# A change to a kernel

A Trainium2 kernel in Tile for eight cores. Each change is traced through the code before it is run; then its result is given, and at the end why.

## The inputs

From the reference program:

~~~python
kernel_name = 'mk_xattn_seq_d2_seqx_r8_a01c1d'
~~~

The reference program's inputs, by name, type and shape, before any split over the cores:

~~~text
x: bfloat16 [2, 512, 128]
ctx_768: bfloat16 [2, 154, 96]
L0_xattn_Wq: bfloat16 [128, 128]
L0_xattn_bq: bfloat16 [128]
L0_xattn_Wk: bfloat16 [96, 128]
L0_xattn_bk: bfloat16 [128]
L0_xattn_Wv: bfloat16 [96, 128]
L0_xattn_bv: bfloat16 [128]
L0_xattn_Wo: bfloat16 [128, 128]
L0_xattn_bo: bfloat16 [128]
L0_xattn_ln_g: bfloat16 [128]
L0_xattn_ln_b: bfloat16 [128]
L0_xattn_W1: bfloat16 [128, 512]
L0_xattn_b1: bfloat16 [512]
L0_xattn_W2: bfloat16 [512, 128]
L0_xattn_b2: bfloat16 [128]
L1_xattn_Wq1: bfloat16 [128, 1024]
L1_xattn_Wk1: bfloat16 [128, 1024]
L1_xattn_Wv1: bfloat16 [128, 1024]
L1_xattn_Wo1: bfloat16 [1024, 128]
L1_xattn_bo1: bfloat16 [128]
L1_xattn_Wq2: bfloat16 [128, 1024]
L1_xattn_Wk2: bfloat16 [96, 1024]
L1_xattn_Wv2: bfloat16 [96, 1024]
L1_xattn_Wo2: bfloat16 [1024, 128]
L1_xattn_bo2: bfloat16 [128]
L1_xattn_Wp: bfloat16 [128, 1024]
L1_xattn_bp: bfloat16 [1024]
L1_xattn_Wf: bfloat16 [512, 128]
L1_xattn_bf: bfloat16 [128]
L1_xattn_g1: bfloat16 [128]
L1_xattn_b1: bfloat16 [128]
L1_xattn_g2: bfloat16 [128]
L1_xattn_b2: bfloat16 [128]
L1_xattn_g3: bfloat16 [128]
L1_xattn_b3: bfloat16 [128]
~~~

## The kernel

This version passes the check below. Parts that the changes do not touch are left out, as marked.

~~~python
import numpy as np
import ml_dtypes
from concourse import mybir
import concourse.bass as bass
AF = mybir.ActivationFunctionType
OP = mybir.AluOpType
BF = mybir.dt.bfloat16
F32 = mybir.dt.float32
P = 128
SAFE_LO, SAFE_HI = 1e-30, 1e30
EXPSET = "natural_log_exp_and_others"
GELUSET = "gelu_and_others"
def input_shard_spec():
    return {
        "x": ("core_a", ("core_b", "hbm"), None),
        "ctx_768": ("core_a", None, None),
        "L1_xattn_Wq1": (None, ("core_a", "core_b", "hbm")),
        "L1_xattn_Wk1": (None, ("core_a", "core_b", "hbm")),
        "L1_xattn_Wq2": (None, ("core_b", "hbm")),
        "L1_xattn_Wk2": (None, ("core_b", "hbm")),
        "L1_xattn_Wv2": (None, ("core_b", "hbm")),
    }
def _consts():
    p = np.arange(P)
    bd = (p[:, None] // 32 == p[None, :] // 32).astype(np.float32)
    h = np.arange(16)
    live = (p[:, None] % 32 < 26)
    m0 = ((p[:, None] // 32 == h[None, :] // 4) & live).astype(np.float32)
    m2 = ((p[:, None] // 32 == h[None, :] % 4) & live).astype(np.float32)
    mj = ((p[:, None] // 8) % 4 == np.arange(4)[None, :]).astype(np.float32)
    hm = (p[:, None] // 8 == h[None, :]).astype(np.float32)
    return np.concatenate([bd, m0, m2, mj, hm], axis=1).astype(ml_dtypes.bfloat16)
def _ind4():
    ind4 = np.zeros((4, 4, P))
    for c in range(4):
        ind4[c, c] = 1
    return ind4.reshape(4, 512).astype(ml_dtypes.bfloat16)
def kernel(tc, ins, outs):
    nc = tc.nc
    out = outs[0]
    L0 = lambda n: ins["L0_xattn_" + n]
    L1 = lambda n: ins["L1_xattn_" + n]
    groups = [list(range(8))]
    ppid = nc.tensor.partition_id()
    slot0 = nc.tensor.snap((ppid // 4) * 4)
    slotv = nc.vector.snap((nc.vector.partition_id() // 4) * 4)
    slotp = nc.gpsimd.snap((nc.gpsimd.partition_id() // 4) * 4)
    ctab = nc.inline_tensor(_consts(), name="ctab")
    itab = nc.inline_tensor(_ind4(), name="itab")
    with (
        tc.sbuf_pool(name="w", bufs=1) as wp,
        tc.sbuf_pool(name="a", bufs=1) as ap,
        tc.sbuf_pool(name="d", bufs=2) as dp,
        tc.sbuf_pool(name="e", bufs=8) as ep,
        tc.sbuf_pool(name="f", bufs=1) as fp,
        tc.psum_pool(name="pm", bufs=2) as pm,
        tc.psum_pool(name="po", bufs=2) as po,
        tc.psum_pool(name="pss", bufs=2) as pss,
    ):
        def after(inst, first):
            tc.add_manual_dep(inst.ins, first.ins.name,
                              mybir.DependencyInfo(mybir.DependencyClass.NoSync, mybir.DependencyReason.DATA),
                              reason="order")
        def wt(name, shape, src, eng):
            t = wp.tile(shape, BF, name=name)
            last[0] = eng.dma_start(out=t[:], in_=src)
            if eng is nc.gpsimd:
                after(last[0], idi)
            return t
        last = [None]
        def row(src, n=1):
            return src[:].rearrange("(a f) -> a f", a=n)
        zero = wp.tile([P, 8], BF, name="zero")
        seen = wp.tile([P, 2, 8], BF, name="seen")
        nc.vector.memset(zero[:], 0.0)
        zf = wp.tile([P, P], BF, name="zf")
        nc.vector.memset(zf[:], 0.0)
        def fill(t, n, prev):
            for _ in range(n):
                if t.dtype == BF:
                    m = nc.tensor.transpose(t, zf[:], zf[:])
                else:
                    m = nc.tensor.matmul(t, lhsT=zf[:], rhs=zf[:], start=True, stop=True)
                if prev is not None:
                    after(m, prev)
            return m
        seent = pm.tile([P, P], F32, tag="m", name="seenp")
        seenp = seent[0:1, 0:1]
        sni = nc.tensor.matmul(seenp, lhsT=zero[:, 0:1], rhs=zero[:, bass.ds(slot0, 1)], start=True, stop=True)
        ident_t = wp.tile([P, P], BF, name="ident")
# ... lines 91 to 93 left out
        vc = wp.tile([P, len(vlist)], BF, name="vc")
        bqd = nc.gpsimd.dma_start(out=vc[:, 0:1], in_=L0("bq")[:].rearrange("(p a) -> p a", a=1))
        idi = nc.gpsimd.affine_select(out=ident_t[:], in_=ident_t[:], compare_op=OP.not_equal, fill=1.0, base=0,
                                      pattern=[[-1, P]], channel_multiplier=1)
        ident = ident_t[:]
        after(idi, bqd)
        col = {(n, f is L0): i for i, (n, f) in enumerate(vlist)}
        rows = wp.tile([1, 5, P], BF, name="rows")
        rlist = [("bo", L0), ("b2", L0), ("bo1", L1), ("bo2", L1), ("bf", L1)]
        roff = {n: i for i, (n, f) in enumerate(rlist)}
        def vload(n, f, eng):
            i = col[(n, f is L0)]
            last[0] = eng.dma_start(out=vc[:, i:i + 1], in_=f(n)[:].rearrange("(p a) -> p a", a=1))
            if eng is nc.gpsimd:
                after(last[0], idi)
        def rload(n, f, eng):
            last[0] = eng.dma_start(out=rows[:, roff[n], :], in_=row(f(n)))
        sp, act, gp = nc.sync, nc.scalar, nc.gpsimd
        cx = wt("cx", [77, 2, 96], ins["ctx_768"][0].rearrange("(p two) f -> p two f", two=2), sp)
# ... lines 113 to 115 left out
        cst = wt("cst", [P, 180], ctab[:, :], sp)
        tables = {"last": nc.scalar.preload_act_table_set(EXPSET)}
        after(tables["last"], last[0])
        vload("bv", L0, gp)
        after(last[0], idi)
        wv0 = wt("wv0", [96, P], L0("Wv")[:, :], sp)
        wk2 = wt("wk2", [96, 256], L1("Wk2")[:, :], sp)
        wv2 = wt("wv2", [96, 256], L1("Wv2")[:, :], sp)
        rload("bo", L0, gp)
        after(last[0], idi)
        wo0 = wt("wo0", [P, P], L0("Wo")[:, :], gp)
        vload("ln_g", L0, gp)
        vload("ln_b", L0, gp)
        b1r = wt("b1r", [4, P], row(L0("b1"), 4), gp)
        ind4 = wt("ind4", [4, 512], itab[:, :], gp)
        gpl = last[0]
        vload("g1", L1, sp)
        wq2 = wt("wq2", [P, 256], L1("Wq2")[:, :], sp)
# ... lines 134 to 157 left out
        ones = wp.tile([1, P], BF, name="ones")
        onesc = wp.tile([P, 1], BF, name="onesc")
        nc.vector.memset(onesc[:], 1.0)
        nc.vector.memset(ones[:], 1.0)
        eps = wp.tile([P, 1], F32, name="eps")
        nc.vector.memset(eps[:], 1e-5)
        mhalf = wp.tile([P, 1], F32, name="mhalf")
        nc.vector.memset(mhalf[:], -0.5)
        v0m = ap.tile([P, 16, 9], BF, name="v0m")
        v0l = ap.tile([P, 16, 9], BF, name="v0l")
        vo = ap.tile([P, 16, 65], BF, name="vo")
        ctxT = ap.tile([96, 160], BF, name="ctxT")
        KM, KL, VM, VL, XW = 0, 512, 640, 900, 965
        xco = ap.tile([P, XW], BF, name="xco")
# ... lines 172 to 176 left out
        nc.vector.memset(vlo[:, 64:65], 1.0)
        nc.vector.memset(vo[:, :, 64:65], 1.0)
        def misc(shape, dt=F32, nm="m"):
            return pm.tile(shape, dt, tag="m", name=nm)
        def rowbias(ps, n, start, stop):
            nc.tensor.matmul(ps, lhsT=ones[:, 0:ps.shape[0]], rhs=rows[:, roff[n], :], start=start, stop=stop)
        def c_(n, l0=False):
            i = col[(n, l0)]
            return vc[:, i:i + 1]
        nc.vector.tensor_copy(seen[:, 0, 0:1], zero[:, bass.ds(slotv, 1)])
        after(nc.gpsimd.tensor_copy(seen[:, 1, 0:1], zero[:, bass.ds(slotp, 1)]), gpl)
        fill(seent[:], 9, sni)
        tcx = misc([96, 2, 80], BF, nm="tcx")
        for i in range(2):
            tci = nc.tensor.transpose(tcx[:, i, 0:77], cx[:, i, :], ident[0:77, 0:77])
        nc.vector.tensor_copy(ctxT[:, 0:154].rearrange("p (a b) -> p a b", a=2), tcx[:, :, 0:77])
        tx = misc([P, P], BF, nm="tx")
        fill(tx[:], 1, tci)
        txi = nc.tensor.transpose(tx[:], x0[:], ident)
        xT = ap.tile([P, P], BF, name="xT")
        xti = nc.vector.tensor_copy(xT[:], tx[:])
        ctxl4 = ap.tile([96, 4, 32], BF, name="ctxl4")
        ctxL = ctxl4[:].rearrange("p a b -> p (a b)")
        kpl = po.tile([P, P], F32, tag="o", name="kpl")
        kpm = po.tile([P, P], F32, tag="o", name="kpm")
        fill(kpl[:], 1, txi)
        nc.tensor.matmul(kpl[:], lhsT=wk0[:], rhs=ctxT[:, 128:160].unsqueeze(1).broadcast_to([96, 4, 32]),
                         start=True, stop=True)
        kpi = nc.tensor.matmul(kpm[:], lhsT=wk0[:], rhs=ctxT[:, 0:128], start=True, stop=True)
        qps = [pss.tile([P, P], F32, tag="s", name="qps") for _ in range(2)]
        for t in qps:
            qpi = nc.tensor.matmul(t[:], lhsT=wq0[:], rhs=xT[:], start=True, stop=True)
        k0m = ap.tile([P, P], BF, name="k0m")
        k0l = ap.tile([P, P], BF, name="k0l")
        bqm = ap.tile([P, 1], F32, name="bqm")
        mjf = ap.tile([P, 1], F32, name="mjf")
# ... lines 213 to 215 left out
        after(bqi, mji)
        nc.scalar.copy(k0m[:], kpm[:])
        qb = [ap.tile([P, 3, P], BF, name="qb0"), ap.tile([P, 1, P], BF, name="qb1")]
        qbi = nc.vector.scalar_tensor_tensor(qb[0][:], in0=qps[0][:].unsqueeze(1).broadcast_to([P, 3, P]), scalar=c_("bq", True),
# ... lines 220 to 222 left out
        after(kli, qbi)
        nc.scalar.activation(qb[1][:, 0, :], qps[1][:], AF.Identity, bias=bqm[:], scale=mjf[:])
        sc0 = float(8 ** -0.5)
        el = ap.tile([P, 512], BF, name="el")
        e0 = ap.tile([P, 4, 512], BF, name="e0")
        part = (slice(0, 3), slice(3, 4))
        vps = misc([P, 2, P], nm="vps")
        fi = fill(vps[:, 0, :], 8, qpi)
        def scores0(gq, prev):
            s = pss.tile([P, 2, 4, P], F32, tag="s", name="s")
            for b in range(2):
                for u in range(2):
                    g = gq * 2 + u
                    s0i = nc.tensor.matmul(s[:, u, part[b], :], lhsT=k0m[32 * g:32 * g + 32, :], rhs=qb[b][32 * g:32 * g + 32, :, :],
                                           start=True, stop=True, tile_position=(32 * g, 0))
                    after(s0i, prev)
            tables["last"] = nc.scalar.activation(e0[:, 2 * gq:2 * gq + 2, :].rearrange("p u f -> p (u f)"),
                                                  s[:].rearrange("p u b f -> p (u b f)"), AF.Exp, scale=sc0)
            return s0i
        s0i = scores0(0, fi)
        sl = po.tile([P, 4, P], F32, tag="o", name="sl")
        for b in range(2):
            sli = nc.tensor.matmul(sl[:, part[b], :], lhsT=k0l[:], rhs=qb[b][:], start=True, stop=True)
            after(sli, s0i)
        nc.scalar.activation(el[:], sl[:].rearrange("p a b -> p (a b)"), AF.Exp, scale=sc0)
        s0i = scores0(1, sli)
        for t, v in ((ctxl4[:], ctxT[:, 128:160].unsqueeze(1).broadcast_to([96, 4, 32])), (v0l[:, :, 8:9], m0.unsqueeze(2))):
# ... lines 250 to 255 left out
        k2 = ap.tile([P, 2, 160], BF, name="k2")
# ... lines 257 to 262 left out
        v2p = [nc.tensor.matmul(t[:, 0], lhsT=ctxT[:, 0:128], rhs=wv2[:], start=True, stop=True),
               nc.tensor.matmul(t[:, 1], lhsT=ctxL, rhs=wv2[:], start=True, stop=True)]
        acts = [nc.scalar.copy(vmo[:, :, 0:64], t[:, 0])]
        for j in range(4):
            js = slice(32 * j, 32 * j + 32)
            acts.append(nc.scalar.copy(vlo[js, 0:64], t[js, 1, j, :]))
        wT = ap.tile([P, 4, P], BF, name="wT")
        def wturn(a, ws, pe=None, dve=None):
            t = misc([P, 2, P], BF, nm="wTp")
            for i, w in enumerate(ws):
                tr = nc.tensor.transpose(t[:, i, :], w, ident)
                if pe is not None:
                    after(tr, pe)
            ev = (nc.vector.tensor_copy if dve is not None else nc.scalar.copy)(wT[:, a:a + 2, :], t[:])
            if dve is None:
                acts.append(ev)
            if dve is not None:
                after(ev, dve)
            return tr
        wk1g = wp.tile([P, P], BF, name="wk1g")
        nc.gpsimd.tensor_scalar(wk1g[:], wk1[:], scalar1=c_("g1"), scalar2=None, op0=OP.mult)
        w1g = wp.tile([P, 512], BF, name="w1g")
        nc.gpsimd.tensor_scalar(w1g[:], w1[:], scalar1=c_("ln_g", True), scalar2=None, op0=OP.mult)
        wt2 = wturn(2, (wq2[:, 0:P], wq2[:, P:2 * P]))
        for a in acts:
            after(a, tables["last"])
            tables["last"] = a
        identf = wp.tile([P, P], F32, name="identf")
        after(nc.vector.tensor_copy(identf[:], ident), kli)
        o0 = po.tile([P, 16, 9], F32, tag="o", name="o0")
        fill(o0[:].rearrange("p a b -> p (a b)")[:, 0:P], 7, k2i)
        terms = [(e0, h, h) for h in range(8)] + [(el, j, slice(j, 16, 4)) for j in range(4)] + [(e0, h, h) for h in range(8, 16)]
        o0i = None
        for n, (t, k, h) in enumerate(terms):
            prev = o0i
            lhsT = el[:, k * P:(k + 1) * P] if t is el else e0[:, k // 4, (k % 4) * P:(k % 4 + 1) * P]
            o0i = nc.tensor.matmul(o0[:, h, :], lhsT=lhsT, rhs=(v0l if t is el else v0m)[:, h, :],
                                   start=(n == 0), stop=(n == len(terms) - 1), skip_group_check=True)
            if prev is not None:
                after(o0i, prev)
            if n == 11:
# ... lines 304 to 307 left out
        rall = ap.tile([P, 48, 1], F32, name="rall")
        r0 = rall[:, 0:16]
        nc.vector.reciprocal(r0, o0[:, :, 8:9])
        a0 = ap.tile([P, P], BF, name="a0")
        nc.vector.tensor_tensor(a0[:].rearrange("p (h d) -> p h d", h=16), o0[:, :, 0:8],
                                r0.broadcast_to([P, 16, 8]), op=OP.mult)
        hpst = [pss.tile([P, 8, P], F32, tag="s", name="hps") for _ in range(2)]
        hbi = o0i
        for hps, ks in zip(hpst, ((0, 1), (1, 4))):
            hb = [nc.tensor.matmul(hps[:, 0:ks[1] - ks[0], :], lhsT=b1r[:], rhs=ind4[:, P * ks[0]:P * ks[1]], start=True, stop=False,
                                   skip_group_check=True)]
            for k in range(*ks):
                hb.append(nc.tensor.matmul(hps[:, k - ks[0], :], lhsT=w1[:, k * P:(k + 1) * P], rhs=c_("ln_b", True).broadcast_to([P, P]),
                                           start=False, stop=False, skip_group_check=True))
            for m in hb:
# ... lines 323 to 327 left out
        aT = ap.tile([P, P], BF, name="aT")
        ati = nc.vector.tensor_scalar(aT[:], ta[:], scalar1=c_("bv", True), scalar2=None, op0=OP.add)
        ops = po.tile([P, P], F32, tag="o", name="ops")
        rowbias(ops[:], "bo", True, False)
        opi = nc.tensor.matmul(ops[:], lhsT=aT[:], rhs=wo0[:], start=False, stop=True)
        wturn(0, (wq1[:], wk1g[:]), tai, ati)
        dve_last, zti = [None], [None]
        hti, mvi, hni, tpi = [None], [None], [None], [None]
        def layernorm_T(src, gname, bname, l0, tag, then_gelu, keep=None, mid=None, tp=None, z=None, hold=None, root=None):
            st = dp.tile([P, 6], F32, name="st", tag="st")
            mv = dp.tile([P, 2], F32, name="mv", tag="mv")
            nc.vector.bn_stats(st[:], src)
            mvi[0] = nc.vector.bn_aggr(mv[:], st[:])
            lv = dp.tile([P, 1], F32, name="lv", tag="lv")
            rs = dp.tile([P, 1], F32, name="rs", tag="rs")
            if root is not None:
                dve_last[0] = nc.vector.tensor_scalar(lv[:], mv[:, 1:2], scalar1=1e-5, scalar2=None, op0=OP.add)
                root.tensor_tensor(rs[:], lv[:], mhalf[:], op=OP.pow)
            else:
                ln = nc.scalar.activation(lv[:], mv[:, 1:2], AF.Ln, bias=eps[:])
                ex = nc.scalar.activation(rs[:], lv[:], AF.Exp, scale=-0.5)
            if tables and root is None:
                after(ln, tables["last"])
                tables["last"] = ex
                if then_gelu:
                    tables["last"] = nc.scalar.preload_act_table_set(GELUSET)
                    after(tables["last"], ex)
            if keep is not None:
                kpi_ = nc.vector.tensor_copy(keep, src)
                after(kpi_, mvi[0] if root is None else dve_last[0])
                src = keep
                dve_last[0] = kpi_
            if mid is not None:
                mid()
            hn = dp.tile([P, P], BF, name="hn", tag="hn")
            if hold is not None:
                hold = dve_last[0]
            hni[0] = nc.vector.tensor_scalar(hn[:], src, scalar1=mv[:, 0:1], scalar2=rs[:], op0=OP.subtract, op1=OP.mult)
            if hold is not None:
                after(hni[0], hold)
            if tp is None:
                tp = misc([P, P], BF, nm="tp")
            tpi[0] = nc.tensor.transpose(tp[:], hn[:], ident)
            if z is not None:
                zti[0] = nc.vector.tensor_copy(z, tp[:])
                if gname is None:
                    hti[0] = zti[0]
                    return None
            hT = ap.tile([P, P], BF, name="hT" + tag)
            hti[0] = nc.vector.tensor_scalar(hT[:], tp[:], scalar1=c_(gname, l0), scalar2=c_(bname, l0),
                                             op0=OP.mult, op1=OP.add)
            return hT
        fps = po.tile([P, P], F32, tag="o", name="fps")
        xo = ap.tile([P, P], F32, name="xo")
        fpi = [None]
        def residual0():
            after(nc.vector.tensor_tensor(xo[:], ops[:], x0[:], op=OP.add), mvi[0])
            rowbias(fps[:], "b2", True, False)
            fpi[0] = nc.tensor.matmul(fps[:], lhsT=identf[:], rhs=xo[:], start=False, stop=False)
        mps = []
        for u in range(2):
# ... lines 389 to 391 left out
            after(mpi, opi)
            mps.append(t)
        fill(hpst[0][:, 4, :], 9, mpi)
        zT0 = ap.tile([P, P], BF, name="zT0")
        layernorm_T(ops[:], None, None, True, "0", True, None, residual0, None, zT0[:])
        mo = ap.tile([P, 2 * P], BF, name="mo")
        for u in range(2):
            after(nc.vector.tensor_copy(mo[:, u * P:(u + 1) * P], mps[u][:]), mvi[0])
        mall = ap.tile([P, 8, 2 * P], BF, name="mall")
        with tc.collective(replica_groups=groups, shared_outs=[mall[:]], sems=1) as cc:
            (recv,) = cc.sems
            cc.remote_dma_broadcast_einops(mall[:], mo[:], remote_sem=recv, repeat="R p f -> S p R f")
            cc.wait_inc(recv, 16, acquire=[mall[:]])
        tp1 = misc([P, P], BF, nm="tp")
        fill(tp1[:], 4, tpi[0])
        hg = ap.tile([P, 4, P], BF, name="hg")
        for k in range(4):
            hmm = nc.tensor.matmul(hpst[k > 0][:, k - (k > 0), :], lhsT=w1g[:, k * P:(k + 1) * P], rhs=zT0[:], start=False,
                                   stop=(k in (0, 3)), skip_group_check=True)
        for a, b in ((0, 1), (1, 3), (3, 4)):
            gl = nc.scalar.activation(hg[:, a:b, :], hpst[a > 0][:, a - (a > 0):b - (a > 0), :], AF.Gelu)
            after(gl, tables["last"])
            tables["last"] = gl
        tables["last"] = nc.scalar.preload_act_table_set(EXPSET)
        after(tables["last"], gl)
        fill(tp1[:], 5, hmm)
        for c in range(4):
            f4 = nc.tensor.matmul(fps[:], lhsT=hg[:, c, :], rhs=w2[:, c, :], start=False, stop=(c == 3))
        x1 = ap.tile([P, P], F32, name="x1")
        fill(tp1[:], 18, f4)
        zT = ap.tile([P, P], BF, name="zT")
        xnT = layernorm_T(fps[:], "g1", "b1", False, "1", False, x1[:], None, tp1, zT[:], root=nc.gpsimd)
        gT = ap.tile([P, 16, P], BF, name="gT")
        gmm = [None]
        def dchain(inst):
            if dve_last[0] is not None:
                after(inst, dve_last[0])
            dve_last[0] = inst
        def gproj(g):
            t = pm.tile([P, 4, P], F32, tag="m", name="gps") if g % 2 == 0 else po.tile([P, 4, P], F32, tag="o", name="gps")
            if g == 0:
                fill(t[:, 0, :], 5, tpi[0])
            for i in range(4):
                h = 4 * g + i
                gmm[0] = nc.tensor.matmul(t[:, i, :], lhsT=mall[:, h // 2, (h % 2) * P:(h % 2 + 1) * P], rhs=xnT[:],
                                          start=True, stop=True)
                if g > 1:
                    after(gmm[0], smm[0])
            if g != 1:
                dchain(nc.vector.tensor_copy(gT[:, 4 * g:4 * g + 4, :], t[:]))
            else:
                nc.scalar.copy(gT[:, 4 * g:4 * g + 4, :], t[:])
        gproj(0)
        gproj(1)
        for b in range(2):
            t = pm.tile([P, 8, 64], F32, tag="m", name="vp") if b == 0 else po.tile([P, 8, 64], F32, tag="o", name="vp")
            vpi = nc.tensor.matmul(t[:], lhsT=xnT[:], rhs=wv1[:, 512 * b:512 * b + 512], start=True, stop=True)
            after(vpi, gmm[0])
            if b == 0:
                voi = nc.vector.tensor_copy(vo[:, 0:8, 0:64], t[:])
            else:
                nc.scalar.copy(vo[:, 8:16, 0:64], t[:])
        wpg = wp.tile([P, 1024], BF, name="wpg")
        dve_last[0] = voi
        dchain(nc.vector.tensor_scalar(wpg[:], wpp[:], scalar1=c_("g3"), scalar2=None, op0=OP.mult))
        xall = ap.tile([P, 8, P], BF, name="xall")
        va = [ap.tile([P, 8, 260], BF, name="va%d" % g) for g in range(4)]
        xka = ap.tile([P, 8, VM], BF, name="xka")
        xva = ap.tile([P, 8, XW - VM], BF, name="xva")
        own = [vo[:, 4 * g:4 * g + 4, :].rearrange("p a d -> p (a d)") for g in range(4)]
        xg = ap.tile([P, 8, P], BF, name="xg")
        cg = ap.tile([96, 8, 160], BF, name="cg")
        moves = [(xall, zT[:])] + list(zip(va, own)) + [(xka, xco[:, 0:VM]), (xva, xco[:, VM:XW]), (xg, x0[:]), (cg, ctxT[:])]
        vx = [ap.tile([P, 4, 260], BF, name="vx%d" % g) for g in range(4)]
        def take(g):
            dchain(nc.vector.tensor_copy(vx[g][:], va[g][:, bass.ds(slotv, 4), :]))
        cct = tc.collective(replica_groups=groups, shared_outs=[m[0][:] for m in moves], sems=len(moves) - 1)
        cc = cct.__enter__()
        def send(k):
            cc.remote_dma_broadcast_einops(moves[k][0][:], moves[k][1], remote_sem=cc.sems[min(k, 7)], repeat="R p f -> S p R f")
        def recv_(k):
            cc.wait_inc(cc.sems[k], 16, acquire=[moves[k][0][:]])
        send(0)
        recv_(0)
        for k in range(1, 5):
            send(k)
        recv_(1)
        def xslot(c):
            return xall[:, bass.ds(slot0 + c, 1), :].rearrange("p a f -> p (a f)")
        on = ap.tile([P, 16, 64], BF, name="on")
        oT = ap.tile([P, 8, P], BF, name="oT")
        def vslot(c, g, i):
            return vx[g][:, c, 65 * i:65 * i + 65]
        pe_last = [None]
        def chain(inst):
            if pe_last[0] is not None:
                after(inst, pe_last[0])
            pe_last[0] = inst
        def achain(inst):
            after(inst, tables["last"])
            tables["last"] = inst
        def norm(ops_, g, base, on, late=None):
            r = rall[:, base + 4 * g:base + 4 * g + 4]
            dchain(nc.vector.reciprocal(r, ops_[:, :, 64:65]))
            if late is not None:
                late.append((ops_, r, g))
                return
            dchain(nc.vector.tensor_tensor(on[:, 4 * g:4 * g + 4, :], ops_[:, :, 0:64], r.broadcast_to([P, 4, 64]), op=OP.mult))
        def turn(g, on, oT, tag="m", n=0):
            t = {"m": pm, "s": pss, "o": po}[tag].tile([P, 2, P], BF, tag=tag, name="oTp") if isinstance(tag, str) else tag
            if n:
                pe_last[0] = fill(t[:, 0, :], n, pe_last[0])
            for i in range(2):
                chain(nc.tensor.transpose(t[:, i, :], on[:, 4 * g + 2 * i:4 * g + 2 * i + 2, :].rearrange("p a d -> p (a d)"), ident))
            return oT[:, 2 * g:2 * g + 2, :], t[:]
        def evac(d, s, eng):
            if eng == "d":
                dchain(nc.vector.tensor_copy(d, s))
            else:
                achain(nc.scalar.copy(d, s))
        def proj(g, oT, wo, y):
            for i in range(2):
                k = 2 * g + i
                chain(nc.tensor.matmul(y, lhsT=oT[:, k, :], rhs=wo[:, k, :], start=False, stop=(k == 7)))
        smm = [None]
        es = []
        def scores(g, cp):
            s = pss.tile([P, 2, 512], F32, tag="s", name="s")
            if smm[0] is None:
                fill(s[:, 0, 0:P], 2, vpi)
            for u in range(2):
                smm[0] = nc.tensor.matmul(s[:, u, :], lhsT=xslot(2 * cp + u),
                                 rhs=gT[:, 4 * g:4 * g + 4, :].rearrange("p a b -> p (a b)"), start=True, stop=True)
                if pe_last[0] is not None:
                    chain(smm[0])
            e = ep.tile([P, 2, 512], BF, tag="e", name="e")
            for u in ((0, 1), (1, 2)) if not es else ((0, 2),):
                tables["last"] = nc.scalar.activation(e[:, u[0]:u[1], :], s[:, u[0]:u[1], :], AF.Exp, scale=0.125)
            es.append(e)
        units = [(g, cp) for g in range(4) for cp in range(2)]
        scores(*units[0])
        scores(*units[1])
        gproj(2)
        scores(*units[2])
        take(0)
        gproj(3)
        scores(*units[3])
        for u in range(2):
            t = pm.tile([P, 2, 160], F32, tag="m", name="kk") if u else po.tile([P, 2, 160], F32, tag="o", name="kk")
            sl_ = slice(64 * u, 64 * u + 64)
            for i in range(2):
                mm = nc.tensor.matmul(t[:, i, :], lhsT=wT[sl_, 2 + i, :], rhs=k2[sl_, i, :], start=True, stop=True,
                                      tile_position=(64 * u, 0))
                after(mm, smm[0])
            for lo, hi, n in ((KM, KL, P), (KL, VM, 32)):
                off = 0 if n == P else P
                dst = xco[:, lo:hi].rearrange("p (i u s) -> p u i s", i=2, u=2)[:, u]
                dchain(nc.vector.tensor_copy(dst, t[:, :, off:off + n]))
        send(5)
        recv_(2)
        recv_(3)
        recv_(4)
        for k in (6, 7, 8):
            send(k)
        recv_(5)
        recv_(6)
        cc.wait_inc(cc.sems[7], 32, acquire=[xg[:], cg[:]])
        cct.__exit__(None, None, None)
        v2m = ap.tile([P, 4, 260], BF, name="v2m")
        kxm = [ap.tile([P, 512], BF, name="kxm%d" % c) for c in range(4)]
        kxl = ap.tile([P, 4, P], BF, name="kxl")
        v2l = [ap.tile([P, 2, 260], BF, name="v2l%d" % c) for c in range(2)]
        def kcopy(c, base, eng):
            return eng.tensor_copy(kxm[c][:], xka[:, bass.ds(base + c, 1), KM:KL].rearrange("p a f -> p (a f)"))
        for c in (2, 3):
            kcopy(c, slotp, nc.gpsimd)
        for c in range(2):
            v2i = nc.gpsimd.tensor_tensor(v2l[c][:].rearrange("p c (j d) -> p c j d", d=65),
                                          xva[:, bass.ds(slotp + 2 * c, 2), VL - VM:XW - VM].unsqueeze(2).broadcast_to([P, 2, 4, 65]),
                                          m2[:, 0:4].unsqueeze(1).unsqueeze(3).broadcast_to([P, 2, 4, 65]), op=OP.mult)
        okall = ap.tile([P, 8], F32, name="okall")
        after(nc.gpsimd.memset(okall[:], 0.0), v2i)
        y1 = None
        ogs = {}
        def attend_unit(u):
            g, cp = units[u]
            if cp == 0:
                ogs[g] = (pss if g == 3 else po).tile([P, 4, 65], F32, tag="s" if g == 3 else "o", name="og")
            og = ogs[g]
            for v in range(2):
                c = 2 * cp + v
                for i in range(4):
                    chain(nc.tensor.matmul(og[:, i, :], lhsT=es[u][:, v, i * P:(i + 1) * P], rhs=vslot(c, g, i),
                                           start=(c == 0 and i == 0), stop=(c == 3 and i == 3), skip_group_check=True))
            if cp == 1:
                norm(og, g, 16, on)
        scores(*units[4])
        take(1)
        attend_unit(0)
        scores(*units[5])
        attend_unit(1)
        take(2)
        scores(*units[6])
        attend_unit(2)
        scores(*units[7])
        take(3)
        attend_unit(3)
        t0 = turn(0, on, oT)
        attend_unit(4)
        attend_unit(5)
        evac(*t0, "a")
        attend_unit(6)
        attend_unit(7)
        t1 = turn(1, on, oT, "s")
        evac(*t1, "a")
        y1 = misc([P, P], nm="y1")
        chain(nc.tensor.matmul(y1[:], lhsT=identf[:], rhs=x1[:], start=True, stop=False))
        t2 = turn(2, on, oT, "o")
        evac(*t2, "a")
        chain(nc.tensor.matmul(y1[:], lhsT=ones[:], rhs=rows[:, roff["bo1"], :], start=False, stop=False))
        proj(0, oT, wo1, y1[:])
        t3 = turn(3, on, oT)
        evac(*t3, "d")
        proj(1, oT, wo1, y1[:])
        proj(2, oT, wo1, y1[:])
        proj(3, oT, wo1, y1[:])
        x2 = ap.tile([P, P], F32, name="x2")
        y2 = misc([P, P], nm="y2")
        sl2 = po.tile([P, 4, P], F32, tag="o", name="sl2")
        fill(sl2[:, 0, :], 10, pe_last[0])
        def residual2():
            chain(nc.tensor.matmul(y2[:], lhsT=ones[:], rhs=rows[:, roff["bo2"], :], start=True, stop=False))
            chain(nc.tensor.matmul(y2[:], lhsT=identf[:], rhs=x2[:], start=False, stop=False))
            fill(sl2[:, 0, :], 5, pe_last[0])
            dchain(nc.vector.tensor_copy(kxl[:], xka[:, bass.ds(slotv, 4), KL:VM]))
            dchain(kcopy(0, slotv, nc.vector))
        x2T = layernorm_T(y1[:], "g2", "b2", False, "2", False, x2[:], residual2, None, None, True)
        kc = kcopy(1, slotv, nc.vector)
        after(kc, hni[0])
        after(hti[0], kc)
        dve_last[0] = hti[0]
        dchain(nc.vector.tensor_copy(v2m[:], xva[:, bass.ds(slotv, 4), 0:VL - VM]))
        on2 = ap.tile([P, 16, 64], BF, name="on2")
        oT2 = ap.tile([P, 8, P], BF, name="oT2")
        el2 = ap.tile([P, 4, P], BF, name="el2")
        e2 = []
        fill(sl2[:, 0, :], 5, tpi[0])
        for g in range(4):
            nc.tensor.matmul(sl2[:, g, :], lhsT=kxl[:, g, :], rhs=x2T[:], start=True, stop=True)
        nc.scalar.activation(el2[:], sl2[:], AF.Exp, scale=0.125)
        def cross_scores(g):
            s = (pss, pss, po, pm)[g].tile([P, 4, P], F32, tag="ssom"[g], name="s2")
            for i in range(4):
                mm = nc.tensor.matmul(s[:, i, :], lhsT=kxm[g][:, i * P:i * P + P], rhs=x2T[:], start=True, stop=True)
                if g:
                    chain(mm)
                else:
                    pe_last[0] = mm
            e = ep.tile([P, 4, P], BF, tag="e", name="e2")
            tables["last"] = nc.scalar.activation(e[:], s[:], AF.Exp, scale=0.125)
            e2.append(e)
        late = []
        def cross_unit(g, t=None):
            og = (pss, po)[g % 2].tile([P, 4, 65], F32, tag="so"[g % 2], name="og2")
            chain(nc.tensor.matmul(og[:], lhsT=el2[:, g, :], rhs=v2l[g // 2][:, g % 2, :].rearrange("p (h d) -> p h d", d=65),
                                   start=True, stop=False, skip_group_check=True))
            if t is not None:
                pe_last[0] = fill(t, 2, pe_last[0])
            for i in range(4):
                chain(nc.tensor.matmul(og[:, i, :], lhsT=e2[g][:, i, :], rhs=v2m[:, g, 65 * i:65 * i + 65],
                                       start=False, stop=(i == 3), skip_group_check=True))
            norm(og, g, 32, on2, late if g > 1 else None)
        cross_scores(0)
        cross_scores(1)
# ... lines 666 to 671 left out
        def gbias(t, base, lo, hi):
            hst.append((t, base, lo, hi))
            chain(nc.tensor.matmul(t, lhsT=bpr[:, base // 4, :], rhs=ind4[:, P * lo:P * hi], start=True, stop=False))
            for c in range(lo, hi):
                k = base + c
                chain(nc.tensor.matmul(t[:, c - lo, :], lhsT=wpp[:, k * P:(k + 1) * P], rhs=c_("b3").broadcast_to([P, P]),
                                       start=False, stop=False))
        hgt = [pss.tile([P, 8, P], F32, tag="s", name="hgt")]
        cross_unit(3, hgt[0][:, 4, :])
        for o_, r_, g in late:
            dchain(nc.vector.tensor_tensor(on2[:, 4 * g:4 * g + 4, :], o_[:, :, 0:64], r_.broadcast_to([P, 4, 64]), op=OP.mult))
        evac(*turn(0, on2, oT2), "a")
        evac(*turn(1, on2, oT2, "o"), "a")
        gbias(hgt[0][:, 0:1, :], 4, 0, 1)
        pe_last[0] = fill(hgt[0][:, 4, :], 2, pe_last[0])
        evac(*turn(2, on2, oT2), "a")
        proj(0, oT2, wo2, y2[:])
        evac(*turn(3, on2, oT2, "s"), "d")
        proj(1, oT2, wo2, y2[:])
        pe_last[0] = fill(hgt[0][:, 4, :], 2, pe_last[0])
        proj(2, oT2, wo2, y2[:])
        proj(3, oT2, wo2, y2[:])
        x3 = ap.tile([P, P], F32, name="x3")
        hgt.append(pss.tile([P, 8, P], F32, tag="s", name="hgt"))
        hat = [po.tile([P, 4, P], F32, tag="o", name="hat") for _ in range(2)]
# ... lines 697 to 699 left out
        zT3 = ap.tile([P, P], BF, name="zT3")
        layernorm_T(y2[:], None, None, False, "3", True, x3[:], None, None, zT3[:])
        ok = ap.tile([P, 48], F32, name="ok")
        ok2 = ap.tile([P, 48], F32, name="ok2")
        okp = ap.tile([P, 1], F32, name="okp")
# ... lines 705 to 709 left out
        after(okr, mvi[0])
        with tc.collective(replica_groups=groups, shared_outs=[okall[:]], sems=1) as cc:
            (recv,) = cc.sems
            cc.remote_dma_broadcast_einops(okall[:].unsqueeze(2), okp[:], remote_sem=recv, repeat="R p f -> S p R f")
            cc.wait_inc(recv, 16, acquire=[okall[:]])
        gg = ap.tile([P, 4, P], BF, name="gg")
        ag = ap.tile([P, 4, P], BF, name="ag")
        okb = ap.tile([P, 8], BF, name="okb")
        nc.gpsimd.tensor_copy(okb[:], okall[:])
        okps = misc([1, 8], nm="okps")
        okm_ = nc.tensor.matmul(okps[:], lhsT=onesc[:], rhs=okb[:], start=True, stop=True)
        after(okm_, tpi[0])
        y3 = [misc([64, P], nm="y3"), misc([64, P], nm="y3")]
        x3h = ap.tile([P, 2, P], BF, name="x3h")
        after(nc.vector.tensor_copy(x3h[:, 0, :], x3[:]), hti[0])
        x3i = nc.vector.tensor_tensor(x3h[:, 1, :], x3[:], x3h[:, 0, :], op=OP.subtract)
        for t, base, lo, hi in hst:
# ... lines 727 to 739 left out
        oki = ap.tile([1, 8], mybir.dt.int32, name="oki")
        okm = ap.tile([1, 1], mybir.dt.int32, name="okm")
# ... lines 742 to 744 left out
        for a, b, gt in ((0, 1, hst[0][0]), (1, 3, hst[1][0]), (3, 4, hst[3][0])):
            gl = nc.scalar.activation(gg[:, a:b, :], gt, AF.Gelu)
            after(gl, tables["last"])
            tables["last"] = gl
            agi = nc.vector.tensor_tensor(ag[:, a:b, :], hat[0][:, a:b, :], gg[:, a:b, :], op=OP.mult)
            for e in range(2):
# ... lines 751 to 754 left out
        xf = ap.tile([64, 2 * P], BF, name="xf")
        nc.scalar.copy(xf[:, 0:P], y3[0][:])
        nc.scalar.copy(xf[:, P:2 * P], y3[1][:])
        every = ap.tile([64, 8, 2 * P], BF, name="every")
        halves = (slice(0, 32), slice(32, 64))
        with tc.collective(replica_groups=groups, shared_outs=[every[h] for h in halves], sems=2) as cc:
            for h, sem in zip(halves, cc.sems):
                cc.remote_dma_broadcast_einops(every[h], xf[h], remote_sem=sem, repeat="R p f -> S p R f")
# ... lines 763 to 767 left out
        def fallback():
            ds = bass.ds
            X = mybir.AxisListType.X
            def ft(shape, name, dt=BF):
                return fp.tile(shape, dt, tag=name, name=name)
            def transposed(src, name, rows_=P, cols=P):
                t = misc([cols, rows_], BF, nm="ftp")
                nc.tensor.transpose(t[:], src, ident)
                o = ft([cols, rows_], name)
                nc.vector.tensor_copy(o[:], t[:])
                return o
            def mm_sb(lhsT, rhs, m, n, name):
                t = misc([m, n], nm="fmm")
                nc.tensor.matmul(t[:], lhsT=lhsT, rhs=rhs, start=True, stop=True)
                o = ft([m, n], name)
                nc.vector.tensor_copy(o[:], t[:])
                return o
            def attend(qT, kT, scale, dst, vals, d):
                n = kT.shape[-1]
                s = misc([P, n], nm="fs")
                nc.tensor.matmul(s[:], lhsT=qT, rhs=kT, start=True, stop=True)
                mx = ft([P, 1], "fmx", F32)
                nm = ft([P, 1], "fnm", F32)
                sm = ft([P, 1], "fsm", F32)
                rc = ft([P, 1], "frc", F32)
                nc.vector.tensor_reduce(mx[:], s[:], axis=X, op=OP.max)
                nc.vector.tensor_scalar(nm[:], mx[:], scalar1=-scale, scalar2=None, op0=OP.mult)
                p = ft([P, n], "fp%d" % n)
                nc.scalar.activation(p[:], s[:], AF.Exp, bias=nm[:], scale=scale, accum_out=sm[:])
                nc.vector.reciprocal(rc[:], sm[:])
                parts = [transposed(p[:, a:min(a + P, n)], "fpT%d" % (a + n), cols=min(P, n - a)) for a in range(0, n, P)]
                o = po.tile([P, d], F32, tag="o", name="fo")
                for i, (pt, v) in enumerate(zip(parts, vals)):
                    nc.tensor.matmul(o[:], lhsT=pt[:], rhs=v, start=(i == 0), stop=(i == len(vals) - 1))
                nc.vector.tensor_scalar(dst, o[:], scalar1=rc[:], scalar2=None, op0=OP.mult)
            def out_proj(onat, w, bias, res, name):
                y = po.tile([P, P], F32, tag="o", name="fy")
                rowbias(y[:], bias, True, False)
                for k in range(8):
                    oT_ = transposed(onat[:, k * P:(k + 1) * P], "foT")
                    nc.tensor.matmul(y[:], lhsT=oT_[:], rhs=w[:, k, :], start=False, stop=(k == 7))
                o = ft([P, P], name, F32)
                nc.vector.tensor_tensor(o[:], y[:], res, op=OP.add)
                return o
            tables.clear()
            x1g = ap.tile([P, 8, P], F32, name="x1g")
            xng = ap.tile([P, 8, P], BF, name="xng")
            zng = ap.tile([P, 8, P], BF, name="zng")
            fout = ap.tile([P, 8, P], BF, name="fout")
            with tc.For_i(0, 8, 1) as i:
# ... lines 818 to 829 left out
                an = ft([P, P], "fan")
                with tc.For_i(0, 16, 1) as h:
                    qm = ft([P, P], "fqm")
                    nc.vector.tensor_tensor(qm[:], qT[:], hm[:, ds(h, 1)].broadcast_to([P, P]), op=OP.mult)
# ... lines 834 to 837 left out
                    nc.vector.tensor_copy(vl[:], vL[:, ds(h * 8, 8)])
                    attend(qm[:], kT[:], float(8 ** -0.5), oh[:], [vh[:], vl[:]], 8)
                    nc.vector.tensor_copy(an[:, ds(h * 8, 8)], oh[:])
                t = misc([P, P], BF, nm="fta")
# ... lines 842 to 844 left out
                ops_ = po.tile([P, P], F32, tag="o", name="fops")
# ... lines 846 to 850 left out
                hp = pss.tile([P, 4, P], F32, tag="s", name="fhp")
# ... lines 852 to 856 left out
                f_ = po.tile([P, P], F32, tag="o", name="ff")
# ... lines 858 to 868 left out
            with tc.For_i(0, 8, 4) as b0:
# ... lines 870 to 873 left out
                with tc.For_i(0, 4, 1) as j:
# ... lines 875 to 879 left out
                    xbf = zb[:].rearrange("p a f -> p (a f)")
                    with tc.For_i(0, 16, 1) as h:
                        whs = ft([P, 64], "fwh")
                        mh = ft([P, P], "fmh")
# ... lines 884 to 887 left out
                        oh = ft([P, 64], "foh2")
                        attend(qT[:], xbf, 0.125, oh[:], [v[:] for v in vs], 64)
                        nc.vector.tensor_copy(onat[:, ds(h * 64, 64)], oh[:])
                    xb2 = out_proj(onat, wo1, "bo1", xi[:], "fx2")
                    xq = layernorm_T(xb2[:], "g2", "b2", False, "f", False)
                    onat = ft([P, 1024], "fon")
                    with tc.For_i(0, 4, 1) as c:
                        xs_ = ft([P, XW], "fxc")
                        nc.vector.tensor_copy(xs_[:, 0:VM], xka[:, ds(b0 + c, 1), :].rearrange("p a f -> p (a f)"))
# ... lines 897 to 910 left out
                    for base in (4, 0):
                        t = pss.tile([P, 4, P], F32, tag="s", name="fhp")
# ... lines 913 to 921 left out
                    y = po.tile([P, P], F32, tag="o", name="fy3")
# ... lines 923 to 932 left out
~~~

## The check

Each version is built for the chip and then run in the instruction-level simulator with its race detector on. The run must end, and the outputs must be finite and agree with the reference within bounds. A version can fail by a data race, a semaphore race, a deadlock, NaN or inf, wrong values, a read of memory that it has not written, or a refusal by the build. The simulator fills memory that was never written with NaN and refuses most reads of bytes that still belong to an earlier tile. Tile gives a tile its slot at its first write; tiles of one tag take their slots in the order in which the code first writes them, while other ready work may be reordered; a deadlock over slots is found when the kernel is built. The race detector takes semaphore waits and drains, with what follows from them, as order. Queue order serves between TensorE's matmuls and transposes, except in the row-tile case below; on another engine it does not order a compute instruction's write after an earlier compute instruction's read, whatever the distance. It also counts as data races, when nothing orders them, two engines on one PSUM bank and 32-partition quadrant, reads included; two matmuls from different row tiles of one tiling mode into one bank and quadrant; and two Pool instructions in which different Q7 cores both read or both write the same 16 partitions, the cores being counted from each operand's start partition. A wait on an engine's compute instruction covers its earlier compute instructions. Most reads of SBUF or PSUM bytes last written under another tensor's name are refused, padding included.

## Change 1, to the kernel above

~~~diff
--- before.py
+++ after.py
@@ -51,7 +51,7 @@
         tc.sbuf_pool(name="w", bufs=1) as wp,
         tc.sbuf_pool(name="a", bufs=1) as ap,
         tc.sbuf_pool(name="d", bufs=2) as dp,
-        tc.sbuf_pool(name="e", bufs=8) as ep,
+        tc.sbuf_pool(name="e", bufs=9) as ep,
         tc.sbuf_pool(name="f", bufs=1) as fp,
         tc.psum_pool(name="pm", bufs=2) as pm,
         tc.psum_pool(name="po", bufs=2) as po,
@@ -435,24 +435,24 @@
                 h = 4 * g + i
                 gmm[0] = nc.tensor.matmul(t[:, i, :], lhsT=mall[:, h // 2, (h % 2) * P:(h % 2 + 1) * P], rhs=xnT[:],
                                           start=True, stop=True)
-                if g > 1:
-                    after(gmm[0], smm[0])
-            if g != 1:
-                dchain(nc.vector.tensor_copy(gT[:, 4 * g:4 * g + 4, :], t[:]))
-            else:
-                nc.scalar.copy(gT[:, 4 * g:4 * g + 4, :], t[:])
-        gproj(0)
-        gproj(1)
-        for b in range(2):
+                after(gmm[0], smm[0])
+            dchain(nc.vector.tensor_copy(gT[:, 4 * g:4 * g + 4, :], t[:]))
+        def vproj(b):
             t = pm.tile([P, 8, 64], F32, tag="m", name="vp") if b == 0 else po.tile([P, 8, 64], F32, tag="o", name="vp")
             vpi = nc.tensor.matmul(t[:], lhsT=xnT[:], rhs=wv1[:, 512 * b:512 * b + 512], start=True, stop=True)
             after(vpi, gmm[0])
+            smm[0] = vpi
             if b == 0:
-                voi = nc.vector.tensor_copy(vo[:, 0:8, 0:64], t[:])
+                nc.scalar.copy(vo[:, 0:8, 0:64], t[:])
             else:
-                nc.scalar.copy(vo[:, 8:16, 0:64], t[:])
+                dchain(nc.vector.tensor_copy(vo[:, 8:16, 0:64], t[:]))
+        smm = [tpi[0]]
+        dve_last[0] = hti[0]
+        gproj(0)
+        vproj(0)
+        gproj(1)
+        vproj(1)
         wpg = wp.tile([P, 1024], BF, name="wpg")
-        dve_last[0] = voi
         dchain(nc.vector.tensor_scalar(wpg[:], wpp[:], scalar1=c_("g3"), scalar2=None, op0=OP.mult))
         xall = ap.tile([P, 8, P], BF, name="xall")
         va = [ap.tile([P, 8, 260], BF, name="va%d" % g) for g in range(4)]
@@ -513,29 +513,32 @@
             for i in range(2):
                 k = 2 * g + i
                 chain(nc.tensor.matmul(y, lhsT=oT[:, k, :], rhs=wo[:, k, :], start=False, stop=(k == 7)))
-        smm = [None]
-        es = []
-        def scores(g, cp):
+        cells = [(g, c) for g in range(4) for c in range(4)]
+        groups_ = [cells[0:1]] + [cells[k:k + 2] for k in range(1, 15, 2)] + [cells[15:16]]
+        es = {}
+        def scores(k):
+            n = len(groups_[k])
             s = pss.tile([P, 2, 512], F32, tag="s", name="s")
-            if smm[0] is None:
-                fill(s[:, 0, 0:P], 2, vpi)
-            for u in range(2):
-                smm[0] = nc.tensor.matmul(s[:, u, :], lhsT=xslot(2 * cp + u),
-                                 rhs=gT[:, 4 * g:4 * g + 4, :].rearrange("p a b -> p (a b)"), start=True, stop=True)
+            if k == 0:
+                fill(s[:, 0, 0:P], 2, smm[0])
+            for u, (g, c) in enumerate(groups_[k]):
+                smm[0] = nc.tensor.matmul(s[:, u, :], lhsT=xslot(c), rhs=gT[:, 4 * g:4 * g + 4, :].rearrange("p a b -> p (a b)"),
+                                          start=True, stop=True)
                 if pe_last[0] is not None:
                     chain(smm[0])
             e = ep.tile([P, 2, 512], BF, tag="e", name="e")
-            for u in ((0, 1), (1, 2)) if not es else ((0, 2),):
-                tables["last"] = nc.scalar.activation(e[:, u[0]:u[1], :], s[:, u[0]:u[1], :], AF.Exp, scale=0.125)
-            es.append(e)
-        units = [(g, cp) for g in range(4) for cp in range(2)]
-        scores(*units[0])
-        scores(*units[1])
+            tables["last"] = nc.scalar.activation(e[:, 0:n, :], s[:, 0:n, :], AF.Exp, scale=0.125)
+            for u, cell in enumerate(groups_[k]):
+                es[cell] = e[:, u, :]
+        scores(0)
+        scores(1)
         gproj(2)
-        scores(*units[2])
+        scores(2)
         take(0)
         gproj(3)
-        scores(*units[3])
+        scores(3)
+        recv_(2)
+        take(1)
         for u in range(2):
             t = pm.tile([P, 2, 160], F32, tag="m", name="kk") if u else po.tile([P, 2, 160], F32, tag="o", name="kk")
             sl_ = slice(64 * u, 64 * u + 64)
@@ -548,7 +551,6 @@
                 dst = xco[:, lo:hi].rearrange("p (i u s) -> p u i s", i=2, u=2)[:, u]
                 dchain(nc.vector.tensor_copy(dst, t[:, :, off:off + n]))
         send(5)
-        recv_(2)
         recv_(3)
         recv_(4)
         for k in (6, 7, 8):
@@ -573,35 +575,35 @@
         after(nc.gpsimd.memset(okall[:], 0.0), v2i)
         y1 = None
         ogs = {}
-        def attend_unit(u):
-            g, cp = units[u]
-            if cp == 0:
-                ogs[g] = (pss if g == 3 else po).tile([P, 4, 65], F32, tag="s" if g == 3 else "o", name="og")
-            og = ogs[g]
-            for v in range(2):
-                c = 2 * cp + v
+        def attend(*qs):
+            for q in qs:
+                g, c = cells[q]
+                if c == 0:
+                    ogs[g] = (pss if g == 3 else po).tile([P, 4, 65], F32, tag="s" if g == 3 else "o", name="og")
+                og = ogs[g]
                 for i in range(4):
-                    chain(nc.tensor.matmul(og[:, i, :], lhsT=es[u][:, v, i * P:(i + 1) * P], rhs=vslot(c, g, i),
+                    chain(nc.tensor.matmul(og[:, i, :], lhsT=es[cells[q]][:, i * P:(i + 1) * P], rhs=vslot(c, g, i),
                                            start=(c == 0 and i == 0), stop=(c == 3 and i == 3), skip_group_check=True))
-            if cp == 1:
-                norm(og, g, 16, on)
-        scores(*units[4])
-        take(1)
-        attend_unit(0)
-        scores(*units[5])
-        attend_unit(1)
+                if c == 3:
+                    norm(og, g, 16, on)
+        scores(4)
+        attend(0, 1, 2)
+        scores(5)
+        attend(3)
         take(2)
-        scores(*units[6])
-        attend_unit(2)
-        scores(*units[7])
+        attend(4)
+        scores(6)
+        attend(5, 6)
+        scores(7)
+        attend(7)
         take(3)
-        attend_unit(3)
+        attend(8)
+        scores(8)
+        attend(9, 10)
         t0 = turn(0, on, oT)
-        attend_unit(4)
-        attend_unit(5)
+        attend(11, 12, 13, 14)
         evac(*t0, "a")
-        attend_unit(6)
-        attend_unit(7)
+        attend(15)
         t1 = turn(1, on, oT, "s")
         evac(*t1, "a")
         y1 = misc([P, P], nm="y1")
~~~

### Trace

1. The diff, in order.
 - `ep` goes from `bufs=8` to `bufs=9` (tag "e", [P,2,512] BF, 2 KiB per partition per slot).
 - `gproj`: `after(gmm[0], smm[0])` becomes unconditional, and every gT copy goes to Vector through `dchain`.
 - The V loop becomes `vproj(b)`. Its vp0 copy moves to Scalar, its vp1 copy to Vector, and `smm[0] = vpi`. The order is now gproj(0), vproj(0), gproj(1), vproj(1). `smm = [tpi[0]]` and `dve_last[0] = hti[0]` are set first.
 - `scores(k)` works over nine groups of cells (sizes 1, 2×7, 1) in tag "s". `es` becomes a dict, and Exp covers `0:n`.
 - `recv_(2)` and `take(1)` move ahead of the kk matmuls and `send(5)`.
 - `attend(*qs)` replaces `attend_unit`, in a new order with takes, scores and turn(0).

2. Names. `gproj` reads `smm` when called, and `smm = [tpi[0]]` is assigned before `gproj(0)`. `tpi[0]` is by then the transpose of the "1" layernorm. `vpi` is now local to `vproj`, and its old reader, `fill(..., vpi)`, now takes `smm[0]`, which is that instruction from vproj(1). `voi` loses its one printed reader. Does `attend` collide with the fallback's `attend(qT, kT, ...)`? That `def` sits inside `fallback`, so it is local there, and the outer calls happen before it.

3. Manual edges on TensorE: tpi → gproj(0) → vpi0 (`after(vpi, gmm[0])`) → gproj(1) → vpi1 → fill of scores(0). gproj(2) follows the last matmul of scores(1), gproj(3) that of scores(2), and kk that of scores(3). All edges point forward in code order, so there is no cycle.

4. Vector chain: hti, gT 0:4, gT 4:8, vo 8:16, wpg, gT 8:12, take(0), gT 12:16, take(1), four kk copies, norm 0, take(2), norm 1, take(3), norm 2, norm 3. Is hti itself behind any of these? It reads `tp`, filled by a transpose of hn, and needs nothing from gproj. No cycle arises here.

5. PSUM slots (m: 2, o: 2, s: 2 × 2 banks; 8 banks).
 - Tag m: tp1, gps0, vp0, gps2, kk1, t0, y1. vp0 takes tp1's slot, whose last reader is hti, and xnT must exist before vp0 anyway. kk1 takes vp0's slot, freed by the Scalar copy.
 - Tag o: fps, gps1, vp1, gps3, kk0, og0, og1, og2. vp1 takes fps's slot, read only by the layernorm that is already finished for xnT. og2 (cell 8) takes og0's slot, freed by norm 0, which follows attend(3). norm 0 waits on kk copies and cell 3, neither of which needs og2.
 - Each copy reads its own tile, so a Scalar read of vp0 and a Vector read of gps0 are in different banks.

6. Tag s: s0 to s8, og3, the t1 tile. s8 takes s6's slot after exp 6. og3 is first written by cell 12, in `attend(11, 12, 13, 14)` after scores(8), and takes s7's slot after exp 7. t1 takes s8's slot after exp 8. Is the TensorE chain consistent with that order? scores(8) is chained after cell 8, og3 after turn(0), t1 after cell 15. Until the first attend `pe_last` is None, so scores(4) is unchained, but it needs only exp 2's release. No slot waits on its own successor.

7. Cells by hand, with q = 4g + c. Group 0 is (0,0), group 1 is (0,1),(0,2), group 2 is (0,3),(1,0), group 4 is (1,3),(2,0), group 6 is (2,3),(3,0), group 8 is (3,3). Before attend(0,1,2), groups 0–4 are issued. attend(3) and attend(4) need group 2; 5 and 6 need 3; 7 and 8 need 4; 9 and 10 need 5; 11 and 12 need 6; 13 and 14 need 7; 15 needs 8. scores(6) comes before attend(5,6), scores(7) before attend(7), scores(8) before attend(9,10). Every key exists at its lookup, and 0 to 15 each appear once.

8. gT reads. scores(2) already reads gT 4:8, which gproj(1) writes ahead of it. scores(4) reads gT 8:12 from gproj(2), and scores(6) reads gT 12:16 from gproj(3). All writers precede their readers in code, so Tile tracks them.

9. Half-used tiles. With n = 1, `s[:, 0, :]` alone is written and `s[:, 0:1, :]` alone is read into `e[:, 0:1, :]`. The dict holds only `e[:, 0, :]` for groups 0 and 8. Is `e[:, 1, :]` ever read there? No key points to it, so the unwritten half stays unread. The fill of `s[:, 0, 0:P]` is overwritten by a start=True matmul on the same engine.

10. Tag e: nine live groups fill nine slots, and all nine stay live without a wait. With eight, group 8 would have reused group 0's slot. e2 tiles (1 KiB) reuse slots after their attends and are fully written by Exp before being read. Space grows by 2 KiB per partition, which is small.

11. Accumulation. For each og, `start=(c == 0 and i == 0)` clears the bank's bits, as the Trainium skill's PSUM page describes: later first writes to other columns overwrite, then add. Cells of one g run c = 0, 1, 2, 3 in the chain, and the stop and norm come at c = 3. og1 opening at cell 4 is in another slot than og0. Sums are the same as before.

12. vx. take(0) precedes cells 0–3 and take(1) cells 4–7. take(2) comes after attend(3) and before cell 8, take(3) before cell 12. take(2) and take(3) read va2 and va3 after recv_(3) and recv_(4), which stay ahead of the attends.

13. The moved `recv_(2)`. take(1) reads `va[1]` = `moves[2][0]`, and `cc.wait_inc(cc.sems[2], 16, acquire=[moves[2][0][:]])` precedes it in code, as recv_(1) precedes take(0) inside the same collective. Can it hang the cores? send(5) now sits behind take(1) through the kk copies, and so behind every core's send(2). send(2) needs only vo 4:8 (Scalar copy of vp0 plus memset) and recv_(0), neither of which needs send(5). Semaphore 2 is still met by one send and one wait of 16, and no other count changes.

14. vo writers. Scalar writes vo[:, 0:8, 0:64] and Vector vo[:, 8:16, 0:64], with column 64 from the early memset. The sends read `own`, tracked under the name `vo`. Scalar and Vector may both read PSUM and write SBUF. Scalar copy is in every table set by the Trainium skill's ScalarE page, so its place among Exps does no harm.

15. turn(0) reads on[:, 0:4], written by norm 0 after attend(3). `evac(*t0, "a")` follows exp 8 through `tables["last"]`. exp 8 needs scores(8), which does not need t0's evacuation. t3 later takes t0's slot after that evacuation.

16. Weighing: no fault was reached. The riskiest new access is the early Vector read of `va[1]` in take(1), closed by recv_(2)'s acquire directly ahead of it. Next is og3's slot behind the ninth scores tile, closed by exp 7 depending on nothing later. Lines left out could still use a removed name, which the printed text cannot show. The forecast is that the version passes.

Verdict before the run: it passes the check (chance of passing: 87 in 100).

### Result

The version passed the check.

## Why change 1 passed

A near version failed with a data race:

~~~text
concourse.bass_interp.WorkerRaceCondition: Worker process crashed during simulation: 1 (exit code 1), 2 (exit code 1), 3 (exit code 1), 7 (exit code 1), 8 (exit code 1)
Worker 1 raised bass_rust.RaceCondition: Multi-core race on va1_494: prior op issued by core 0, current op issued by core 0 (detected on core 0)
READ(va1_494) without proper synchronization with prior op WRITE(va1_494) that updates collective_3_88 to 2, but this READ only waited on collective_3_88 >= 0.
[cut]
~~~

From that version to this one:

~~~diff
--- before.py
+++ after.py
@@ -538,4 +538,5 @@
         gproj(3)
         scores(3)
+        recv_(2)
         take(1)
         for u in range(2):
@@ -551,5 +552,4 @@
                 dchain(nc.vector.tensor_copy(dst, t[:, :, off:off + n]))
         send(5)
-        recv_(2)
         recv_(3)
         recv_(4)
~~~

The easiest place to break is the early `take(1)`. It copies `va[1]`, which is `moves[2][0]`, a buffer that all eight cores write into.

By the settled rule of the tools, a plain `cc.wait_inc` executes nothing by itself. It makes this core's later accesses of the `acquire=` buffers wait for the count. So `recv_(2)` protects `take(1)` only if it stands ahead of it in the code. Here it does: the copy waits for 16 on `cc.sems[2]`, 2 from each of eight senders.

In the near version `take(1)` stood in the same early place while `recv_(2)` came after `send(5)`. Its message fits: a READ of `va1_494` that "only waited on collective_3_88 >= 0", against a WRITE that raises the semaphore to 2. The pair is likely the `take(1)` copy and core 0's own push from `send(2)`; the message names neither instruction. In the kernel before the change, `take(1)` followed `scores(*units[4])`, well after `recv_(2)`.

The early wait closes no cycle. `send(5)` sits behind `take(1)` through the kk copies in `dchain`, but `send(2)` reads only `vo[:, 4:8, :]`, which no later send feeds. The regrouped scores also hold: sixteen cells appear once each, every group is scored before its attend, and the nine `e` tiles have nine slots.

On a chip. No chip run of this version is shown, and a pass in the simulator leaves that open.

The trace in hindsight. The forecast was right. Step 13 decided it, naming `take(1)`'s read of `va[1]` and the `acquire=` of `recv_(2)` ahead of it; the near version's race confirms that this line is what matters.

One detail of step 13 is false: "send(2) needs only vo 4:8 (Scalar copy of vp0 plus memset) and recv_(0)". `recv_(0)` acquires only `xall`, which `send(2)` neither reads nor writes, so `send(2)` does not need it. The no-hang conclusion stands without it. Step 10 overstates with "all nine stay live": `scores(8)` is chained after cell 8, so groups 0 to 4 have had their last reads earlier in the TensorE order, and the ninth slot only spares group 8 a reuse of group 0's slot.

The result settles that the slots of steps 5, 6 and 10 give no deadlock when the kernel is built. The doubt in step 16 over removed names in left-out lines is settled as well: the version built and ran.

To carry over. When a read of a collective's receive buffer is moved earlier, check that the `wait_inc` with that buffer in `acquire=` still stands ahead of it in code order. Then check that the sends feeding that count do not depend on anything now placed behind the read.
